# A change to a kernel

A Trainium2 kernel in Tile for eight cores. Each change is traced through the code before it is run; then its result is given, and at the end why.

## The inputs

From the reference program:

~~~python
kernel_name = 'mk_rec_standalone_d1_rec_9885f0'
~~~

The reference program's inputs, by name, type and shape, before any split over the cores:

~~~text
r_inputs: bfloat16 [4096, 201, 64]
L0_rec_att_bn_gamma: bfloat16 [192]
L0_rec_att_bn_beta: bfloat16 [192]
L0_rec_att_bn_mean: bfloat16 [192]
L0_rec_att_bn_var: bfloat16 [192]
L0_rec_att_W1: bfloat16 [192, 128]
L0_rec_att_b1: bfloat16 [128]
L0_rec_att_W2: bfloat16 [128, 64]
L0_rec_att_b2: bfloat16 [64]
L0_rec_att_W3: bfloat16 [64, 1]
L0_rec_att_b3: bfloat16 [1]
L0_rec_din_bn_gamma: bfloat16 [128]
L0_rec_din_bn_beta: bfloat16 [128]
L0_rec_din_bn_mean: bfloat16 [128]
L0_rec_din_bn_var: bfloat16 [128]
L0_rec_din_W1: bfloat16 [128, 200]
L0_rec_din_b1: bfloat16 [200]
L0_rec_din_W2: bfloat16 [200, 80]
L0_rec_din_b2: bfloat16 [80]
L0_rec_f_W: bfloat16 [80, 1]
L0_rec_f_b: bfloat16 [1]
~~~

## The kernel

This version passes the check below. Lines that stand in the diff are not repeated here, as marked.

~~~python
from contextlib import ExitStack
import concourse.tile as tile
from concourse import bass, mybir
from concourse import dve_ops
BF = mybir.dt.bfloat16
F32 = mybir.dt.float32
ALU = mybir.AluOpType
ACTF = mybir.ActivationFunctionType
ENG = mybir.EngineType
NB = 512
BLK = 32
NBLK = NB // BLK
SL = 50
IB = 25
NI = NBLK * IB
CH = 4
NCH = NI // CH
G = 2
# ... lines 19 to 24 stand in the diff
def col(v):
    return v.rearrange("(p o) -> p o", o=1)
def kernel(tc, ins, outs):
    nc = tc.nc
    x = ins["r_inputs"]
    P = {k[len("L0_rec_"):]: v for k, v in ins.items() if k != "r_inputs"}
    out = outs[0]
    with ExitStack() as es:
        es.enter_context(nc.allow_non_contiguous_dma(reason="small parameter vectors"))
        es.enter_context(nc.allow_low_precision(reason="bf16 activations"))
# ... lines 35 to 168 stand in the diff
                                    pattern=[[-4, 16]], channel_multiplier=1)
            nc.gpsimd.affine_select(out=m, in_=m, compare_op=ALU.is_ge, fill=0.0, base=3,
                                    pattern=[[4, 16]], channel_multiplier=-1)
        b2f = cst.tile([128, 1], F32, name="b2f")
# ... lines 173 to 215 stand in the diff
                k = i // IB
                e = min((c + 1) * CH, (k + 1) * IB)
# ... lines 218 to 274 stand in the diff
                                in1=a[:].rearrange("p i r -> p (i r)").unsqueeze(2).to_broadcast([128, SL, 16]),
                                op=ALU.mult)
                mas[k] = m
# ... lines 278 to 362 stand in the diff
            inc = co.remote_dma_broadcast_einops(every[:], y[:], remote_sem=recv, repeat="R p f -> S p R f")
            co.wait_inc(recv, inc, acquire=[every[:]])
        nc.sync.dma_start(out=out[:, :].rearrange("(p f) o -> p (f o)", p=1), in_=every[:].rearrange("p r f -> p (r f)"))
~~~

## The check

Each version is built for the chip and then run in the instruction-level simulator with its race detector on. The run must end, and the outputs must be finite and agree with the reference within bounds. A version can fail by a data race, a semaphore race, a deadlock, NaN or inf, wrong values, a read of memory that it has not written, or a refusal by the build. The simulator fills memory that was never written with NaN and refuses most reads of bytes that still belong to an earlier tile. Tile gives a tile its slot at its first write; tiles of one tag take their slots in the order in which the code first writes them, while other ready work may be reordered; a deadlock over slots is found when the kernel is built.

## Change 1, to the kernel above

~~~diff
--- before.py
+++ after.py
@@ -19,6 +19,7 @@
 EPS = 0.001
 SLOPE = 0.0003
 XTB = 7
+SHARE = (1, 0, None)
 BIG = 3.4028234663852886e38
 def input_shard_spec():
     return {"r_inputs": (("core_a", "core_b", "hbm"), None, None)}
@@ -35,134 +36,131 @@
         cst = es.enter_context(tc.sbuf_pool(name="cst", bufs=1))
         xnp = es.enter_context(tc.sbuf_pool(name="xn", bufs=11))
         xtp = es.enter_context(tc.sbuf_pool(name="xt", bufs=XTB))
-        h1p = es.enter_context(tc.sbuf_pool(name="h1", bufs=5))
+        h1p = es.enter_context(tc.sbuf_pool(name="h1", bufs=6))
         h2p = es.enter_context(tc.sbuf_pool(name="h2", bufs=4))
         aip = es.enter_context(tc.sbuf_pool(name="ai", bufs=2))
         map_ = es.enter_context(tc.sbuf_pool(name="ma", bufs=3))
         psp = es.enter_context(tc.psum_pool(name="psp", bufs=1))
-        p1 = psp.tile([128, 4, 512], F32, name="p1")
+        p1 = [psp.tile([128, 512], F32, name=f"p1{q}") for q in range(4)]
         p2 = psp.tile([128, 2, 512], F32, name="p2")
-        zw = psp.tile([128, 2, 512], F32, name="zw")
+        zw = [psp.tile([128, 512], F32, name=f"zw{r}") for r in range(2)]
+        es.enter_context(tc.manual_schedule(engines={ENG.PE, ENG.Activation, ENG.DVE, ENG.Pool}))
         xn, xt = [None] * NBLK, [None] * NBLK
         def xsrc(k):
             return x[k * BLK:(k + 1) * BLK, 0:200, :].rearrange("b (j s) d -> b j (s d)", j=4)
-        xt[0] = xtp.tile([128, IB, 128], BF, name="xt")
-        xn[0] = xnp.tile([128, SL * 64], BF, name="xn")
-        cuts = [0, 8, 16, 25]
-        for a, b in zip(cuts, cuts[1:]):
-            nc.sync.dma_start(out=xn[0][:, a * 128:b * 128], in_=xsrc(0)[:, :, a * 128:b * 128])
         def load(k):
             xn[k] = xnp.tile([128, SL * 64], BF, name="xn")
             nc.sync.dma_start(out=xn[k][:], in_=xsrc(k))
         def flip(k):
             xt[k] = xtp.tile([128, IB, 128], BF, name="xt")
             nc.sync.dma_start_transpose(out=xt[k][:], in_=xn[k][:])
-        vr = cst.tile([4, 192], BF, name="vr")
+        def row(v):
+            return v.rearrange("(o p) -> o p", o=1)
+        def twice(v):
+            return v.unsqueeze(0).to_broadcast([2] + list(v.shape))
+        cuts = [0, 8, 16, IB]
+        pieces = list(zip(cuts, cuts[1:]))
+        xn0 = [cst.tile([128, b - a, 128], BF, name=f"xn0{a}") for a, b in pieces]
+        xt0 = [cst.tile([128, b - a, 128], BF, name=f"xt0{a}") for a, b in pieces]
+        def load0(q):
+            a, b = pieces[q]
+            nc.sync.dma_start(out=xn0[q][:].rearrange("p i q -> p (i q)"), in_=xsrc(0)[:, :, a * 128:b * 128])
+        vgv = cst.tile([2, 192], BF, name="vgv")
+        vbm = cst.tile([2, 192], BF, name="vbm")
         w1 = cst.tile([128, 3, 128], BF, name="w1")
         news = cst.tile([128, 4, 64], BF, name="news")
-        nc.scalar.dma_start(out=vr[3:4, :], in_=P["att_bn_var"].rearrange("(o p) -> o p", o=1))
-        nc.gpsimd.dma_start(out=vr[0:1, :], in_=P["att_bn_gamma"].rearrange("(o p) -> o p", o=1))
-        nc.scalar.dma_start(out=w1[0:64], in_=P["att_W1"].rearrange("(c p) h -> p c h", p=64))
-        nc.gpsimd.dma_start(out=vr[1:2, :], in_=P["att_bn_beta"].rearrange("(o p) -> o p", o=1))
-        nc.scalar.dma_start(out=w1[64:128], in_=P["att_W1"].rearrange("(c p) h -> p c h", p=64))
-        nc.gpsimd.dma_start(out=vr[2:3, :], in_=P["att_bn_mean"].rearrange("(o p) -> o p", o=1))
+        b1 = cst.tile([65, 128], BF, name="b1")
+        nc.scalar.dma_start(out=vgv[1:2, :], in_=row(P["att_bn_var"]))
+        nc.gpsimd.dma_start(out=vgv[0:1, :], in_=row(P["att_bn_gamma"]))
+        load0(0)
+        for r in range(2):
+            nc.scalar.dma_start(out=w1[r * 64:(r + 1) * 64], in_=P["att_W1"].rearrange("(c p) h -> p c h", p=64))
+        nc.gpsimd.dma_start(out=vbm[0:1, :], in_=row(P["att_bn_beta"]))
+        nc.gpsimd.dma_start(out=vbm[1:2, :], in_=row(P["att_bn_mean"]))
+        load0(1)
         nc.scalar.dma_start(out=news[:], in_=x[:, 200, :].rearrange("(n p) d -> p n d", p=128))
+        load0(2)
         nc.scalar.preload_act_table_set("sigmoid_and_others")
-        load(1)
-        load(2)
-        b1 = cst.tile([128, 1], BF, name="b1")
-        nc.scalar.dma_start(out=b1[:], in_=col(P["att_b1"]))
-        w2 = cst.tile([128, 64], BF, name="w2")
-        nc.scalar.dma_start(out=w2[:], in_=P["att_W2"][:, :])
-        b2 = cst.tile([128, 1], BF, name="b2")
-        w3 = cst.tile([128, 1], BF, name="w3")
-        for r in range(2):
-            nc.scalar.dma_start(out=b2[r * 64:(r + 1) * 64, :], in_=col(P["att_b2"]))
-            nc.scalar.dma_start(out=w3[r * 64:(r + 1) * 64, :], in_=P["att_W3"][:, :])
-        b3 = cst.tile([128, 1], BF, name="b3")
-        nc.scalar.dma_start(out=b3[:], in_=P["att_b3"].rearrange("(o q) -> o q", o=1).to_broadcast([128, 1]))
-        flip(1)
-        for k in range(3, XTB):
+        for k in range(1, XTB):
             load(k)
-            flip(k - 1)
+            if k > 1:
+                flip(k - 1)
         ident = cst.tile([128, 128], BF, name="ident")
         nc.vector.memset(ident[:], 1.0)
         nc.gpsimd.affine_select(out=ident[:], in_=ident[:], compare_op=ALU.is_equal, fill=0.0, base=0,
                                 pattern=[[-1, 128]], channel_multiplier=1)
+        nc.gpsimd.dma_start(out=b1[64:65, :], in_=row(P["att_b1"]))
         half = cst.tile([128, 3], F32, name="half")
         nc.vector.memset(half[:], -0.5)
         mask = cst.tile([128, 16], BF, name="mask")
         nc.vector.memset(mask[:], 1.0)
-        for q, (a, b) in enumerate(zip(cuts, cuts[1:])):
-            for (c0, c1, bank, eng) in ((a, min(b, a + 8), q, q % 2), (a + 8, b, 3, 1)):
-                if c1 <= c0:
-                    continue
-                pt = p1[:, bank, :].bitcast(BF).rearrange("p (i q) -> p i q", q=128)
-                for i in range(c0, c1):
-                    nc.tensor.transpose(pt[:, i - c0, :], xn[0][:, i * 128:(i + 1) * 128], ident[:])
-                if eng:
-                    nc.scalar.copy(out=xt[0][:, c0:c1, :], in_=pt[:, 0:c1 - c0, :])
-                else:
-                    nc.vector.tensor_copy(out=xt[0][:, c0:c1, :], in_=pt[:, 0:c1 - c0, :])
-        pv = zw[:, 0, 0:64].bitcast(BF)
-        for c in range(3):
-            for r in range(2):
-                nc.tensor.transpose(pv[r * 64:(r + 1) * 64, 4 * c:4 * c + 4], vr[:, c * 64:(c + 1) * 64],
-                                    ident[0:4, 0:4])
+        newst = cst.tile([65, NB + BLK], BF, name="newst")
+        nc.vector.memset(newst[0:64, NB:NB + BLK], 0.0)
+        nc.vector.memset(newst[64:65, :], 1.0)
+        def flip0(q):
+            n = pieces[q][1] - pieces[q][0]
+            if q < 2:
+                pt = p1[2 + q][:].bitcast(BF).rearrange("p (i q) -> p i q", q=128)
+            else:
+                pt = p2[:].rearrange("p a f -> p (a f)").bitcast(BF).rearrange("p (i q) -> p i q", q=128)
+            for i in range(n):
+                nc.tensor.transpose(pt[:, i, :], xn0[q][:, i, :], ident[:])
+            (nc.vector.tensor_copy if q == 1 else nc.scalar.copy)(out=xt0[q][:], in_=pt[:, 0:n, :])
+        pv = zw[0][:, 0:64].bitcast(BF)
         av = cst.tile([128, 3, 4], F32, name="av")
-        nc.vector.tensor_copy(out=av[:], in_=pv[:, 0:12].rearrange("p (c q) -> p c q", q=4))
+        def columns(v, o):
+            for c in range(3):
+                for r in range(2):
+                    nc.tensor.transpose(pv[r * 64:(r + 1) * 64, 4 * c + o:4 * c + o + 2], v[:, c * 64:(c + 1) * 64],
+                                        ident[0:2, 0:2])
+            nc.vector.tensor_copy(out=av[:, :, o:o + 2],
+                                  in_=pv[:, 0:12].rearrange("p (c q) -> p c q", q=4)[:, :, o:o + 2])
+        columns(vgv, 0)
         ve = cst.tile([128, 3], F32, name="ve")
-        nc.vector.tensor_scalar(out=ve[:], in0=av[:, :, 3], scalar1=EPS, scalar2=None, op0=ALU.add)
-        sc = cst.tile([128, 3], F32, name="sc")
-        nc.gpsimd.tensor_tensor(out=sc[:], in0=ve[:], in1=half[:], op=ALU.pow)
-        nc.vector.tensor_mul(out=sc[:], in0=sc[:], in1=av[:, :, 0])
+        nc.vector.tensor_scalar(out=ve[:], in0=av[:, :, 1], scalar1=EPS, scalar2=None, op0=ALU.add)
+        rs_ = [cst.tile([128, 2], F32, name="rs0"), cst.tile([128, 1], F32, name="rs1")]
+        nc.gpsimd.tensor_tensor(out=rs_[0][:], in0=ve[:, 0:2], in1=half[:, 0:2], op=ALU.pow)
+        nc.gpsimd.tensor_tensor(out=rs_[1][:], in0=ve[:, 2:3], in1=half[:, 2:3], op=ALU.pow)
+        flip0(0)
+        wg = cst.tile([128, 3, 128], F32, name="wg")
+        for c in (1, 0):
+            nc.vector.tensor_scalar(out=wg[:, c, :], in0=w1[:, c, :], scalar1=av[:, c, 0:1], scalar2=None, op0=ALU.mult)
+        columns(vbm, 2)
         tb = cst.tile([128, 128], F32, name="tb")
-        nc.vector.tensor_scalar(out=tb[:], in0=w1[:, 1, :], scalar1=sc[:, 1:2], scalar2=None, op0=ALU.mult)
+        nc.vector.tensor_scalar(out=tb[:], in0=wg[:, 1, :], scalar1=rs_[0][:, 1:2], scalar2=None, op0=ALU.mult)
         aw = cst.tile([128, 128], BF, name="aw")
-        nc.vector.scalar_tensor_tensor(out=aw[:], in0=w1[:, 0, :], scalar=sc[:, 0:1], in1=tb[:], op0=ALU.mult, op1=ALU.subtract)
-        bw = cst.tile([64, 128], BF, name="bw")
-        nc.vector.scalar_tensor_tensor(out=bw[:], in0=w1[0:64, 2, :], scalar=sc[0:64, 2:3], in1=tb[0:64, :], op0=ALU.mult, op1=ALU.add)
-        sh = cst.tile([128, 3], F32, name="sh")
-        nc.vector.tensor_mul(out=sh[:], in0=sc[:], in1=av[:, :, 2])
-        nc.vector.tensor_sub(out=sh[:], in0=av[:, :, 1], in1=sh[:])
-        w1f = cst.tile([64, 3, 128], F32, name="w1f")
-        nc.gpsimd.tensor_copy(out=w1f[:], in_=w1[0:64])
-        newst = cst.tile([64, NB], BF, name="newst")
-        pn = p2[0:64, 0, 0:256].bitcast(BF)
-        for n in range(4):
-            nc.tensor.transpose(pn[:, n * 128:(n + 1) * 128], news[:, n, :], ident[:])
-        nc.vector.tensor_copy(out=newst[:], in_=pn)
-        pc0 = zw[:, 1, 0:1]
-        for c in range(3):
-            nc.tensor.matmul(pc0, w1f[:, c, :], sh[0:64, c:c + 1], start=c == 0, stop=c == 2)
-        const = cst.tile([128, 1], F32, name="const")
-        nc.vector.tensor_add(out=const[:], in0=pc0, in1=b1[:])
-        pc = p2[:, 1, :]
-        nc.tensor.matmul(pc, bw[:], newst[:], start=True, stop=True)
-        ccx = cst.tile([128, NBLK, BLK, 4], F32, name="ccx")
-        pcv = pc.rearrange("h (k b) -> h k b", b=BLK)
-        nc.vector.tensor_scalar(out=ccx[:, 0], in0=pcv[:, 0, :].unsqueeze(2).to_broadcast([128, BLK, 4]),
-                                scalar1=const[:, 0:1], scalar2=None, op0=ALU.add)
-        nc.scalar.activation(out=ccx[:, 1:].rearrange("h k b j -> h (k b) j"),
-                             in_=pc[:, BLK:].unsqueeze(2).to_broadcast([128, NB - BLK, 4]),
-                             func=ACTF.Identity, bias=const[:, 0:1])
-        chl = cst.tile([128, NBLK, 4, BLK], BF, name="chl")
-        ce = cst.tile([128, NBLK, 128], BF, name="ce")
-        for q, (a, b) in enumerate(((0, 1), (1, 8), (8, 16))):
-            v = nc.vector if q == 0 else nc.gpsimd
-            for r in range(2):
-                v.tensor_copy(out=chl[:, a:b, 2 * r, :], in_=ccx[:, a:b, :, 0])
-                v.tensor_sub(out=chl[:, a:b, 2 * r + 1, :], in0=ccx[:, a:b, :, 0], in1=chl[:, a:b, 2 * r, :])
-            pe_ = zw[:, q % 2, :].bitcast(BF).rearrange("p (k h) -> p k h", h=128)
-            for k in range(a, b):
-                nc.tensor.transpose(pe_[:, k - a, :], chl[:, k].rearrange("h a b -> h (a b)"), ident[:])
-            (nc.vector.tensor_copy if q == 0 else nc.scalar.copy)(out=ce[:, a:b, :], in_=pe_[:, 0:b - a, :])
-        i32 = cst.tile([128, 32], F32, name="i32")
-        nc.vector.tensor_reduce(out=i32[:], in_=ident[:].rearrange("p (q b) -> p b q", q=4), op=ALU.add,
-                                axis=mybir.AxisListType.X)
+        nc.vector.scalar_tensor_tensor(out=aw[:], in0=wg[:, 0, :], scalar=rs_[0][:, 0:1], in1=tb[:],
+                                       op0=ALU.mult, op1=ALU.subtract)
+        sc = cst.tile([64, 3], F32, name="sc")
+        nc.vector.tensor_mul(out=sc[:, 0:2], in0=rs_[0][0:64, :], in1=av[0:64, 0:2, 0])
+        nc.vector.tensor_mul(out=sc[:, 2:3], in0=rs_[1][0:64, :], in1=av[0:64, 2:3, 0])
+        bw = cst.tile([65, 128], BF, name="bw")
+        nc.vector.scalar_tensor_tensor(out=bw[0:64, :], in0=w1[0:64, 2, :], scalar=sc[:, 2:3], in1=tb[0:64, :],
+                                       op0=ALU.mult, op1=ALU.add)
+        sh = cst.tile([64, 3], F32, name="sh")
+        shb = cst.tile([64, 3], BF, name="shb")
+        nc.vector.tensor_mul(out=sh[:], in0=sc[:], in1=av[0:64, :, 3])
+        nc.vector.tensor_sub(out=shb[:], in0=av[0:64, :, 2], in1=sh[:])
+        i32 = cst.tile([128, 32], BF, name="i32")
+        nc.gpsimd.tensor_add(out=i32[:], in0=ident[:, 0:32], in1=ident[:, 64:96])
         ind = cst.tile([128, CH, 32, 4], BF, name="ind")
         for i in range(CH):
             nc.gpsimd.tensor_copy(out=ind[:, i, :, :], in_=i32[:].unsqueeze(2).to_broadcast([128, 32, 4]))
+        pn = zw[1][0:64, 0:256].bitcast(BF)
+        for n in range(4):
+            nc.tensor.transpose(pn[:, n * 128:(n + 1) * 128], news[:, n, :], ident[:])
+        nc.scalar.copy(out=newst[0:64, 0:NB], in_=pn)
+        flip0(1)
+        w2 = cst.tile([128, 64], BF, name="w2")
+        b2 = cst.tile([128, 1], BF, name="b2")
+        w3 = cst.tile([128, 1], BF, name="w3")
+        b3 = cst.tile([128, 1], BF, name="b3")
+        nc.gpsimd.dma_start(out=w2[:], in_=P["att_W2"][:, :])
+        for r in range(2):
+            nc.gpsimd.dma_start(out=b2[r * 64:(r + 1) * 64, :], in_=col(P["att_b2"]))
+        for r in range(2):
+            nc.gpsimd.dma_start(out=w3[r * 64:(r + 1) * 64, :], in_=P["att_W3"][:, :])
+        nc.gpsimd.dma_start(out=b3[:], in_=P["att_b3"].rearrange("(o q) -> o q", o=1).to_broadcast([128, 1]))
         for r in range(2):
             m = mask[r * 64:(r + 1) * 64, :]
             nc.gpsimd.affine_select(out=m, in_=m, compare_op=ALU.is_ge, fill=0.0, base=0,
@@ -173,43 +171,80 @@
         nc.gpsimd.tensor_copy(out=b2f[:], in_=b2[:])
         b3f = cst.tile([128, 1], F32, name="b3f")
         nc.gpsimd.tensor_copy(out=b3f[:], in_=b3[:])
+        CCG = ((0, 1), (1, 4), (4, 16))
+        ccx = [cst.tile([128, b - a, BLK * 4], F32, name=f"ccx{a}") for a, b in CCG]
+        ce = [cst.tile([128, 4, 128], BF, name=f"ce{q}") for q in range(4)]
+        pc = zw[0]
+        def cc_of(k):
+            q = [q for q, (a, b) in enumerate(CCG) if a <= k < b][0]
+            return ccx[q][:, k - CCG[q][0], :]
+        def batch_part():
+            for c in range(3):
+                nc.tensor.matmul(zw[1][64:65, 256:384], shb[:, c:c + 1], w1[0:64, c, :], start=c == 0, stop=c == 2)
+            nc.vector.tensor_add(out=bw[64:65, :], in0=zw[1][64:65, 256:384], in1=b1[64:65, :])
+            nc.tensor.matmul(pc[:], bw[:], newst[:, 0:NB], start=True, stop=True)
+            spread(0, nc.vector.tensor_copy)
+        def spread(q, copy):
+            a, b = CCG[q]
+            copy(out=ccx[q][:].rearrange("h k (b j) -> h (k b) j", j=4),
+                 in_=pc[:, a * BLK:b * BLK].unsqueeze(2).to_broadcast([128, (b - a) * BLK, 4]))
+        def by_rows(q, bank, copy):
+            for k in range(4 * q, 4 * q + 4):
+                for r in range(2):
+                    nc.tensor.matmul(bank[r * 64:(r + 1) * 64, (k - 4 * q) * 128:(k - 4 * q + 1) * 128],
+                                     newst[:, k * BLK:k * BLK + 64], bw[:], start=True, stop=True)
+            copy(out=ce[q][:].rearrange("p k h -> p (k h)"), in_=bank)
         dv = cst.tile([64, 4, 2], BF, name="dv")
-        for q, n in enumerate(("gamma", "beta", "mean", "var")):
-            nc.gpsimd.dma_start(out=dv[:, q, :], in_=P["din_bn_" + n].rearrange("(c p) -> p c", p=64))
         d1 = cst.tile([64, 2, 200], BF, name="d1")
-        nc.gpsimd.dma_start(out=d1[:], in_=P["din_W1"].rearrange("(c p) h -> p c h", p=64))
         db1 = cst.tile([1, 200], BF, name="db1")
-        nc.gpsimd.dma_start(out=db1[:], in_=P["din_b1"].rearrange("(o p) -> o p", o=1))
         d2 = cst.tile([100, 2, 80], BF, name="d2")
-        nc.gpsimd.dma_start(out=d2[:], in_=P["din_W2"].rearrange("(c p) h -> p c h", p=100))
         db2 = cst.tile([1, 80], BF, name="db2")
-        nc.gpsimd.dma_start(out=db2[:], in_=P["din_b2"].rearrange("(o p) -> o p", o=1))
         fw = cst.tile([80, 1], BF, name="fw")
-        nc.gpsimd.dma_start(out=fw[:], in_=P["f_W"][:, :])
         fb = cst.tile([1, 1], BF, name="fb")
-        nc.gpsimd.dma_start(out=fb[:], in_=col(P["f_b"]))
         dvv = cst.tile([64, 2], F32, name="dvv")
-        nc.gpsimd.tensor_scalar(out=dvv[:], in0=dv[:, 3, :], scalar1=EPS, scalar2=1.0, op0=ALU.add, op1=ALU.mult)
         dsc = cst.tile([64, 2], F32, name="dsc")
-        nc.gpsimd.tensor_tensor(out=dsc[:], in0=dvv[:], in1=half[0:64, 0:2], op=ALU.pow)
-        nc.gpsimd.tensor_mul(out=dsc[:], in0=dsc[:], in1=dv[:, 0, :])
         dsh = cst.tile([64, 2], F32, name="dsh")
-        nc.gpsimd.tensor_mul(out=dsh[:], in0=dsc[:], in1=dv[:, 2, :])
-        nc.gpsimd.tensor_sub(out=dsh[:], in0=dv[:, 1, :], in1=dsh[:])
         d1f = cst.tile([64, 2, 200], F32, name="d1f")
-        nc.gpsimd.tensor_copy(out=d1f[:], in_=d1[:])
         du = cst.tile([128, 200], BF, name="du")
         dn = cst.tile([64, 200], BF, name="dn")
-        nc.gpsimd.tensor_scalar(out=du[0:64, :], in0=d1[:, 0, :], scalar1=dsc[:, 0:1], scalar2=1.0, op0=ALU.mult, op1=ALU.mult)
-        nc.gpsimd.tensor_scalar(out=dn[:], in0=d1[:, 1, :], scalar1=dsc[:, 1:2], scalar2=1.0, op0=ALU.mult, op1=ALU.mult)
-        nc.gpsimd.dma_start(out=du[64:128, :], in_=du[0:64, :])
         ones = cst.tile([1, NB], BF, name="ones")
-        nc.gpsimd.memset(ones[:], 1.0)
         fbf = cst.tile([1, 1], F32, name="fbf")
-        nc.gpsimd.tensor_copy(out=fbf[:], in_=fb[:])
         bd1 = cst.tile([1, 200], BF, name="bd1")
+        def din_load():
+            for q, n in enumerate(("gamma", "beta", "mean", "var")):
+                nc.gpsimd.dma_start(out=dv[:, q, :], in_=P["din_bn_" + n].rearrange("(c p) -> p c", p=64))
+            nc.gpsimd.dma_start(out=d1[:], in_=P["din_W1"].rearrange("(c p) h -> p c h", p=64))
+            nc.gpsimd.dma_start(out=db1[:], in_=row(P["din_b1"]))
+            nc.gpsimd.dma_start(out=d2[:], in_=P["din_W2"].rearrange("(c p) h -> p c h", p=100))
+            nc.gpsimd.dma_start(out=db2[:], in_=row(P["din_b2"]))
+            nc.gpsimd.dma_start(out=fw[:], in_=P["f_W"][:, :])
+            nc.gpsimd.dma_start(out=fb[:], in_=col(P["f_b"]))
+        def din_fold():
+            nc.gpsimd.tensor_scalar(out=dvv[:], in0=dv[:, 3, :], scalar1=EPS, scalar2=1.0, op0=ALU.add, op1=ALU.mult)
+            nc.gpsimd.tensor_tensor(out=dsc[:], in0=dvv[:], in1=half[0:64, 0:2], op=ALU.pow)
+            nc.gpsimd.tensor_mul(out=dsc[:], in0=dsc[:], in1=dv[:, 0, :])
+            nc.gpsimd.tensor_mul(out=dsh[:], in0=dsc[:], in1=dv[:, 2, :])
+            nc.gpsimd.tensor_sub(out=dsh[:], in0=dv[:, 1, :], in1=dsh[:])
+            nc.gpsimd.tensor_copy(out=d1f[:], in_=d1[:])
+            nc.gpsimd.tensor_scalar(out=du[0:64, :], in0=d1[:, 0, :], scalar1=dsc[:, 0:1], scalar2=1.0,
+                                    op0=ALU.mult, op1=ALU.mult)
+            nc.gpsimd.tensor_scalar(out=dn[:], in0=d1[:, 1, :], scalar1=dsc[:, 1:2], scalar2=1.0,
+                                    op0=ALU.mult, op1=ALU.mult)
+            nc.gpsimd.dma_start(out=du[64:128, :], in_=du[0:64, :])
+            nc.gpsimd.memset(ones[:], 1.0)
+            nc.gpsimd.tensor_copy(out=fbf[:], in_=fb[:])
         ust = cst.tile([128, NB], BF, name="ust")
         h1s, h2s, mas = {}, {}, {}
+        def xt_ap(k, rs, i, n):
+            if k:
+                return xt[k][rs, i:i + n, :]
+            q = [q for q, (a, b) in enumerate(pieces) if a <= i < b][0]
+            return xt0[q][rs, i - cuts[q]:i - cuts[q] + n, :]
+        def xn_ap(k, rs, i):
+            if k:
+                return xn[k][rs, i * 128:(i + 1) * 128]
+            q = [q for q, (a, b) in enumerate(pieces) if a <= i < b][0]
+            return xn0[q][rs, i - cuts[q], :]
         def segs(c):
             i = c * CH
             while i < (c + 1) * CH:
@@ -218,57 +253,52 @@
                 yield k, i - k * IB, e - i, i - c * CH
                 i = e
         def l1(c):
-            ss = list(segs(c))
-            act = {0: 1, 1: 0, 2: None}[c % 3]
-            pb = [p1[:, (c % 2) * 2 + r, :] for r in range(2)]
-            for k, i0, n, o in ss:
+            for k, i0, n, o in segs(c):
                 for r in range(2):
                     rs = slice(r * 64, (r + 1) * 64)
-                    nc.tensor.matmul(pb[r][:, o * 128:(o + n) * 128], aw[rs, :], xt[k][rs, i0:i0 + n, :],
-                                     start=True, stop=act != r)
-                if act is not None:
-                    rs = slice(act * 64, (act + 1) * 64)
-                    nc.tensor.matmul(pb[act][:, o * 128:(o + n) * 128], ce[rs, k, :], ind[rs, 0:n, :, :],
+                    nc.tensor.matmul(p1[(c % 2) * 2 + r][:, o * 128:(o + n) * 128], aw[rs, :], xt_ap(k, rs, i0, n),
+                                     start=True, stop=SHARE[c % 3] != r)
+        def l1_out(c):
+            act = SHARE[c % 3]
+            pb = [p1[(c % 2) * 2 + r] for r in range(2)]
+            hr = [h1p.tile([128, CH * 128], BF, name=f"h1{r}") for r in range(2)]
+            h1s[c] = hr
+            if act is not None:
+                rs = slice(act * 64, (act + 1) * 64)
+                for k, i0, n, o in segs(c):
+                    nc.tensor.matmul(pb[act][:, o * 128:(o + n) * 128], ce[k // 4][rs, k % 4, :], ind[rs, 0:n, :, :],
                                      start=False, stop=True)
-            h = h1p.tile([128, 2, CH * 128], BF, name="h1")
-            h1s[c] = h
-            def addrelu(o_ap, i_ap, k, n):
-                nc.vector.custom_op(
-                    dve_ops.TENSOR_ADD_SAT,
-                    out=o_ap.rearrange("p (i q) -> p i q", q=128), in0=i_ap.rearrange("p (i q) -> p i q", q=128),
-                    in1=ccx[:, k].rearrange("h b j -> h (b j)").unsqueeze(1).to_broadcast([128, n, 128]),
-                    s0=BIG, s1=0.0)
-            if act is None and len(ss) == 1:
-                b0 = (c % 2) * 2
-                addrelu(h[:].rearrange("p r f -> p (r f)"), p1[:, b0:b0 + 2, :].rearrange("p r f -> p (r f)"),
-                        ss[0][0], 2 * CH)
-                return
             for r in range(2):
                 if act == r:
-                    nc.scalar.activation(out=h[:, r, :], in_=pb[r], func=ACTF.Relu)
-                else:
-                    for k, i0, n, o in ss:
-                        sl = slice(o * 128, (o + n) * 128)
-                        addrelu(h[:, r, sl], pb[r][:, sl], k, n)
+                    nc.scalar.activation(out=hr[r][:], in_=pb[r][:], func=ACTF.Relu)
+                    continue
+                for k, i0, n, o in segs(c):
+                    sl = slice(o * 128, (o + n) * 128)
+                    nc.vector.custom_op(
+                        dve_ops.TENSOR_ADD_SAT,
+                        out=hr[r][:, sl].rearrange("p (i q) -> p i q", q=128),
+                        in0=pb[r][:, sl].rearrange("p (i q) -> p i q", q=128),
+                        in1=cc_of(k).unsqueeze(1).to_broadcast([128, n, 128]), s0=BIG, s1=0.0)
         def l2(cs):
             for q, c in enumerate(cs):
                 for r in range(2):
-                    nc.tensor.matmul(p2[r * 64:(r + 1) * 64, q, :], w2[:], h1s[c][:, r, :], start=True, stop=True)
+                    nc.tensor.matmul(p2[r * 64:(r + 1) * 64, q, :], w2[:], h1s[c][r][:], start=True, stop=True)
             h = h2p.tile([128, G, CH * 128], BF, name="h2")
             nc.scalar.activation(out=h[:, 0:len(cs), :], in_=p2[:, 0:len(cs), :], func=ACTF.Relu, bias=b2f[:, 0:1])
             for q, c in enumerate(cs):
                 h2s[c] = h[:, q, :]
+        ais = {}
         def l3(gi):
             k, i = divmod(gi, IB)
             c, o = divmod(gi, CH)
             for r in range(2):
                 rs = slice(r * 64, (r + 1) * 64)
-                nc.tensor.matmul(zw[:, r, i:i + 1], h2s[c][rs, o * 128:(o + 1) * 128], w3[rs, :],
+                nc.tensor.matmul(zw[r][:, i:i + 1], h2s[c][rs, o * 128:(o + 1) * 128], w3[rs, :],
                                  start=i == 0, stop=True, skip_group_check=True)
             if i == IB - 1:
                 a = aip.tile([128, IB, 2], F32, name="ai")
-                nc.scalar.activation(out=a[:].rearrange("p i r -> p r i"), in_=zw[:, :, 0:IB], func=ACTF.Sigmoid,
-                                     bias=b3f[:, 0:1])
+                for r in range(2):
+                    nc.scalar.activation(out=a[:, :, r], in_=zw[r][:, 0:IB], func=ACTF.Sigmoid, bias=b3f[:, 0:1])
                 m = map_.tile([128, SL, 16], BF, name="ma")
                 v = nc.vector if k == NBLK - 1 else nc.gpsimd
                 v.tensor_tensor(out=m[:], in0=mask[:].unsqueeze(1).to_broadcast([128, SL, 16]),
@@ -278,85 +308,117 @@
         def wsum(k, i):
             for r in range(2):
                 rs = slice(r * 64, (r + 1) * 64)
-                nc.tensor.matmul(zw[:, r, 64:96], xn[k][rs, i * 128:(i + 1) * 128],
-                                 mas[k][rs, 2 * i:2 * i + 2, :],
+                nc.tensor.matmul(zw[r][:, 64:96], xn_ap(k, rs, i), mas[k][rs, 2 * i:2 * i + 2, :],
                                  start=i == 0 and k == NBLK - 1, stop=i == IB - 1, skip_group_check=True)
             if i == IB - 1:
-                for r in range(2):
-                    rs = slice(r * 64, (r + 1) * 64)
-                    nc.vector.tensor_copy(
-                        out=ust[rs, k * BLK:(k + 1) * BLK].rearrange("d (r b) -> d r b", r=2),
-                        in_=zw[rs, :, 64 + 16 * r:80 + 16 * r])
+                for par in range(2):
+                    rs = slice(par * 64, (par + 1) * 64)
+                    for r in range(2):
+                        o = k * BLK + 16 * r
+                        nc.vector.tensor_copy(out=ust[rs, o:o + 16], in_=zw[r][rs, 64 + 16 * par:80 + 16 * par])
         a1 = cst.tile([100, 2, NB], BF, name="a1")
         t1 = cst.tile([100, 2, NB], F32, name="t1")
         a2 = cst.tile([80, NB], BF, name="a2")
         y = cst.tile([1, NB], BF, name="y")
         def din_bias():
             for c in range(2):
-                nc.tensor.matmul(p1[0:1, 3, 0:200], dsh[:, c:c + 1], d1f[:, c, :], start=c == 0, stop=c == 1)
-            nc.vector.tensor_add(out=bd1[:], in0=p1[0:1, 3, 0:200], in1=db1[:])
+                nc.tensor.matmul(p1[3][0:1, 0:200], dsh[:, c:c + 1], d1f[:, c, :], start=c == 0, stop=c == 1)
+            nc.vector.tensor_add(out=bd1[:], in0=p1[3][0:1, 0:200], in1=db1[:])
         def din(lo, hi):
             s, n = slice(lo, hi), hi - lo
             for m in range(2):
                 ms = slice(m * 100, (m + 1) * 100)
-                pd = p1[0:100, m, 0:n]
+                pd = p1[m][0:100, 0:n]
                 nc.tensor.matmul(pd, bd1[:, ms], ones[:, s], start=True, stop=False)
-                nc.tensor.matmul(pd, dn[:, ms], newst[:, s], start=False, stop=False)
+                nc.tensor.matmul(pd, dn[:, ms], newst[0:64, s], start=False, stop=False)
                 nc.tensor.matmul(pd, du[:, ms], ust[:, s], start=False, stop=True)
-            pd = p1[0:100, 0:2, 0:n]
-            nc.vector.tensor_scalar(out=t1[:, :, s], in0=pd, scalar1=SLOPE, scalar2=None, op0=ALU.mult)
-            nc.vector.tensor_tensor(out=a1[:, :, s], in0=pd, in1=t1[:, :, s], op=ALU.max)
-            pd = p1[0:80, 2, 0:n]
+            for m in range(2):
+                pd = p1[m][0:100, 0:n]
+                nc.vector.tensor_scalar(out=t1[:, m, s], in0=pd, scalar1=SLOPE, scalar2=None, op0=ALU.mult)
+                nc.vector.tensor_tensor(out=a1[:, m, s], in0=pd, in1=t1[:, m, s], op=ALU.max)
+            pd = p1[2][0:80, 0:n]
             nc.tensor.matmul(pd, db2[:], ones[:, s], start=True, stop=False)
             for m in range(2):
                 nc.tensor.matmul(pd, d2[:, m, :], a1[:, m, s], start=False, stop=m == 1)
             nc.vector.tensor_scalar(out=t1[0:80, 0, s], in0=pd, scalar1=SLOPE, scalar2=None, op0=ALU.mult)
             nc.vector.tensor_tensor(out=a2[:, s], in0=pd, in1=t1[0:80, 0, s], op=ALU.max)
-            nc.tensor.matmul(p1[0:1, 3, 0:n], fw[:], a2[:, s], start=True, stop=True)
-            nc.scalar.activation(out=y[:, s], in_=p1[0:1, 3, 0:n], func=ACTF.Sigmoid, bias=fbf[:, 0:1])
+            nc.tensor.matmul(p1[3][0:1, 0:n], fw[:], a2[:, s], start=True, stop=True)
+            nc.scalar.activation(out=y[:, s], in_=p1[3][0:1, 0:n], func=ACTF.Sigmoid, bias=fbf[:, 0:1])
         zp = wp = 0
         ready = {}
         rnd = 0
-        biased = False
         flipped = XTB - 1
-        with tc.manual_schedule(engines={ENG.PE, ENG.Activation, ENG.DVE}):
-            while wp < NI:
-                g = rnd * G
-                while flipped < min(NBLK, (g * CH) // IB + XTB):
-                    if flipped + 1 < NBLK:
-                        load(flipped + 1)
-                    flip(flipped)
-                    flipped += 1
-                for c in range(g, min(g + G, NCH)):
-                    l1(c)
-                cs = [c for c in range(g - G, g) if 0 <= c < NCH]
+        def gates(lim):
+            nonlocal zp
+            for _ in range(10):
+                if zp == NI or zp // CH >= lim or (zp % IB == 0 and wp < (zp // IB - 1) * IB):
+                    return
+                l3(zp)
+                zp += 1
+                if zp % IB == 0:
+                    ready[zp // IB - 1] = rnd
+                    return
+        def sums(late):
+            nonlocal wp
+            for _ in range(25 if late else 10):
+                if wp == NI or not ready.get(wp // IB, rnd) + (0 if late else 1) < rnd:
+                    return
+                wsum(*divmod(wp, IB))
+                wp += 1
+                if wp % IB == 0:
+                    if wp == NI - IB:
+                        din(0, NB - BLK)
+                    return
+        while wp < NI:
+            g = rnd * G
+            late = g >= NCH
+            while flipped < min(NBLK, (g * CH) // IB + XTB):
+                if flipped + 1 < NBLK:
+                    load(flipped + 1)
+                flip(flipped)
+                flipped += 1
+            if rnd == 0:
+                l1(0)
+                batch_part()
+                by_rows(0, zw[1][:], nc.scalar.copy)
+                flip0(2)
+                l1_out(0)
+                l1(1)
+                l1_out(1)
+                spread(1, nc.scalar.copy)
+                by_rows(1, p2[:, 0, :], nc.scalar.copy)
+                by_rows(2, p2[:, 1, :], nc.scalar.copy)
+                rnd += 1
+                continue
+            if rnd == 2:
+                spread(2, nc.scalar.copy)
+                by_rows(3, zw[1][:], nc.scalar.copy)
+            if rnd == 6:
+                din_load()
+            if rnd == 12:
+                din_fold()
+            if g < NCH:
+                l1(g)
+                l1_out(g)
+            cs = [c for c in range(g - G, g) if 0 <= c < NCH]
+            if late:
                 if cs:
                     l2(cs)
-                if g >= NCH and not biased:
+                if cs and cs[-1] == NCH - 1:
                     din_bias()
-                    biased = True
-                n = 0
-                while wp < NI and ready.get(wp // IB, rnd) + 1 < rnd and n < 12:
-                    wsum(*divmod(wp, IB))
-                    wp += 1
-                    n += 1
-                    if wp % IB == 0:
-                        if wp == NI - IB:
-                            assert biased
-                            din(0, NB - BLK)
-                        break
-                n = 0
-                while zp < NI and zp // CH < g - G and n < 12:
-                    if zp % IB == 0 and wp < (zp // IB - 1) * IB:
-                        break
-                    l3(zp)
-                    zp += 1
-                    n += 1
-                    if zp % IB == 0:
-                        ready[zp // IB - 1] = rnd
-                        break
-                rnd += 1
-            din(NB - BLK, NB)
+            lim = g - G if late else g - 2 * G
+            if zp // IB < min(zp + 9, lim * CH) // IB:
+                sums(late)
+                gates(lim)
+            else:
+                gates(lim)
+                sums(late)
+            if not late:
+                l1(g + 1)
+                l1_out(g + 1)
+                l2(cs)
+            rnd += 1
+        din(NB - BLK, NB)
         every = cst.tile([1, 8, NB], BF, name="every")
         with tc.collective(replica_groups=[list(range(8))], shared_outs=[every[:]], sems=1) as co:
             (recv,) = co.sems
~~~

### Trace

1. Hunks in order.
- Constants: `SHARE = (1, 0, None)` is added.
- Pools and PSUM: h1 becomes two tags (`h10`, `h11`) of 6 slots. p1 is split into 4 one-bank tiles and zw into 2, while p2 keeps 2 banks, so 8 banks in all. `manual_schedule` now opens early and includes Pool.
- Block 0 moves to `xn0`/`xt0` pieces. `vr` becomes `vgv` and `vbm`.
- Folding: `wg`, `rs_`, a 65-row `bw`, and `newst` of [65, 544]. `ce` is now built by `by_rows`.
- `l1` is split into `l1` and `l1_out`.
- l3, wsum and din use the split banks.
- Main loop: new `gates` and `sums` with 10 items a trip (12 before), new order, and l2 now last in the round.

2. Parameter fold. `vgv` rows are gamma and var, and `columns(vgv, 0)` fills av columns 0 and 1. `vbm` rows are beta and mean, filling columns 2 and 3. `ve` reads column 1, `sc` column 0, and `shb` is column 2 minus sc times column 3: consistent. The 2-byte transposes write pairs starting at 4c+o with o 0 or 2, so every pair is an aligned word, the form the Trainium skill's PSUM page calls exact. `wg[:, 2]` is never written and never read.

3. `by_rows`. lhsT is `newst[:, k*32:k*32+64]`, 65x64. For k = 15 it reaches column 544, and `memset(newst[0:64, NB:NB + BLK], 0.0)` and `memset(newst[64:65, :], 1.0)` cover that. `i32` is now 1 only at p = b and p = 64+b, so the rows belonging to block k+1 are multiplied by zero and are finite. `bw[64:65]` is written in `batch_part` before its first matmul read. Closed.

4. Block 0 pieces. `flip0(0)` and `flip0(1)` put 8 transposes of 128 bf16 into one 2 KiB bank each. `flip0(2)` puts 9 into p2, 8 in bank 0 and 1 in bank 1. Cuts 8 and 16 are multiples of CH, so no `xt_ap` slice crosses a piece.

5. `l1`/`l1_out` on a seam chunk. Chunk 6 has segments (k=0, i0=24, n=1, o=0) and (k=1, i0=0, n=3, o=1), with `SHARE[0] = 1`. In p1[1], `l1` issues columns 0:128 with start=True, then columns 128:512 with start=True. Only afterwards does `l1_out` issue `ce` over 0:128 with start=False. By the Trainium skill's PSUM page a first matmul clears the bits of the whole bank in the quadrants it writes. So the bits of 0:128 are clear, and the `ce` matmul overwrites the `aw` product instead of adding. The old loop finished each segment's `ce` before the next start. On a chip, item 24, r=1, loses its x term: finite wrong gates. The same happens at chunks 12, 18, 31 and so on. On a chip this is a fault of values, whose size against the bounds is not known.

6. zw bits. wsum has no start before the last block and relies on l3(k+1, 0) clearing between wsum(k-1) and wsum(k). When zp stands at a multiple of 25 the branch is `gates` first, so the clear comes before wsum(k, 0). The guard `wp < (zp // IB - 1) * IB` holds it until wsum(k-1) is complete. Closed for order, but that guard can stall zp. Does the stall outrun the 4 h2 slots?

7. Rounds by hand, with g = 2·rnd and lim·CH = 8·rnd − 16.
- zp: rnd 3: 8; 4: 16; 5: 24; 6: 25 (ready[0]=6); 7: 35; 8: 45; 9: 50 (ready[1]=9).
- wsum(0) needs ready+1 < rnd, so rnd 8: 10; 9: 20; 10: 25.
- rnd 10: zp = 50, and 2 < min(59, 64)//25 = 2 is false, so gates go first. wp = 20 < 25, so zp stalls.
- rnd 11: 60; 12: 70; 13: 75 (ready[2]=13), with sums first in rnd 13, so wp = 50.
- rnd 14: 85; 15: 95; 16: 100 (ready[3]=16). wsum(2) runs in 15, 16 and 17. rnd 17: gates first, wp = 70 < 75, stall.
- rnd 18: 110; 19: 120; 20: 125 (ready[4]=20), wp = 100. rnd 21: 135; 22: 145; 23: 150.
- wsum(4): rnd 22: 110; 23: 120; 24: 125. rnd 24: gates first, wp = 120 < 125, stall.
So 50 items pass per 7 rounds while l1 and l2 advance 56. The lag grows by 6 each time.

8. h2 slots. `l2(cs)` in round r writes the pair of chunks 2r−2 and 2r−1. In rnd 17 the pair is 32/33, whose slot belonged to 24/25. Chunk 25 holds items 100 to 103, issued in rnd 18. Activation waits there, but PE in rnd 18 reaches `gates` after l1(36) only. p1[0] and p1[1] were released by the outputs of chunk 34, ahead of the wait on ScalarE. No cycle in that round.

9. Rnd 23, g = 46: `l2([44, 45])`. The h2 tile is the 23rd (index 22) and takes the slot of index 18, pair 36/37. Chunk 37 holds items 148 to 151. zp is 150 after rnd 23, so items 150 and 151 are unread. Rnd 24 issues no l3, so they are read in rnd 25. Therefore the ScalarE `activation(out=h[...], in_=p2[...])` of rnd 23 waits for PE's l3(151) in rnd 25.

10. Does PE get there? In rnd 24 PE issues l1(48), the sums and l1(49). Their p1 banks were released by outputs of chunks 46 and 47, which precede the stalled activation. Then comes `l2([46, 47])`, whose matmuls write p2[:, 0] and p2[:, 1]. These must wait for the rnd 23 activation to read p2. PE is in `manual_schedule`, so rnd 25's l3 cannot move ahead of them. The chain is: activation 44/45 waits for l3(151); l3(151) stands behind l2(46/47) on PE; l2(46/47) waits for activation 44/45. That is a cycle.

11. Can anything break it? `h2p` keeps `bufs=4`. l3 reads `h2s[c]`, so the pair's tile is held until its last reader. p2 is one pair deep with no second buffer. Pool and SP are not in the cycle. The old loop allowed 12 items a trip, so 25 items took 3 trips too, but it ran sums before gates in every round. With gates first, the guard costs a whole extra round.

12. Other places. h1: at most chunks g−2 to g+1 are live, 4 of 6 slots. xt: flip(k_cur+6) reuses the slot of block k_cur−1, whose l1 reads are already issued. din and the collective keep their order: `din_bias` follows the last l2.

13. Ranking. The slot cycle of steps 9 and 10 follows from fixed program order, so it holds on every schedule and would be met when the kernel is built. The fault of step 5 would show only in a run, after the build. The forecast is a deadlock over the h2 slots.

Verdict before the run: it deadlocks (chance of passing: 5 in 100).

### Result

The version deadlocked.

~~~text
concourse.bass_interp.DeadlockException: Deadlock detected!
Tile h2_1468 (needed by I-1469, InstActivation from kernel.py::287) is waiting for a slot of tag 'h2' (without tag= or offset=, a tile's tag is its name) of pool 'h2' (bufs=4); all of that tag's slots are held by h2_1259, h2_1307, h2_1351, h2_1414.
Tile xt_1718 (needed by I-1719, InstDmaTransposeAnt from kernel.py::56) is waiting for a slot of tag 'xt' (without tag= or offset=, a tile's tag is its name) of pool 'xt' (bufs=7); all of that tag's slots are held by xt_1045, xt_1200, xt_1355, xt_1506, xt_562, xt_723, xt_890.
If the tiles on a line above must be live at the same time, raise bufs= for their tag or give some of them another tag.
Core 0, ins I-1476, InstActivation from kernel.py::273 deadlocked waiting for instruction I-1469, InstActivation from kernel.py::287 to start in instruction I-1476
Core 0, ins I-1496, InstActivation from kernel.py::273 deadlocked waiting for instruction I-1476, InstActivation from kernel.py::273 to start in instruction I-1496
Core 0, ins I-1497, InstCustomDveAnt from kernel.py::277 deadlocked waiting for instruction I-1476, InstActivation from kernel.py::273 to start in instruction I-1497
Core 0, ins I-1498, InstMatmult from kernel.py::285 deadlocked waiting for instruction I-1469, InstActivation from kernel.py::287 to complete in instruction I-1498
Core 0, ins I-1499, InstMatmult from kernel.py::285 deadlocked waiting for instruction I-1469, InstActivation from kernel.py::287 to complete in instruction I-1499
Core 0, ins I-1499, InstMatmult from kernel.py::285 deadlocked waiting for instruction I-1498, InstMatmult from kernel.py::285 to start in instruction I-1499
Core 0, ins I-1500, InstMatmult from kernel.py::285 deadlocked waiting for instruction I-1498, InstMatmult from kernel.py::285 to start in instruction I-1500
Core 0, ins I-1501, InstMatmult from kernel.py::285 deadlocked waiting for instruction I-1
~~~

## Trying a fix

Steps 9 and 10: h2_1468's I-1469 holds I-1498's p2. Step 7's gates-first stall causes it; a repair can finish the held-up block's sums first. Step 5's cleared bits can be cured by one start per bank in `l1`. The message is cut at I-1501.

~~~diff
--- before.py
+++ after.py
@@ -258,5 +258,5 @@
                     rs = slice(r * 64, (r + 1) * 64)
                     nc.tensor.matmul(p1[(c % 2) * 2 + r][:, o * 128:(o + n) * 128], aw[rs, :], xt_ap(k, rs, i0, n),
-                                     start=True, stop=SHARE[c % 3] != r)
+                                     start=o == 0, stop=SHARE[c % 3] != r, skip_group_check=True)
         def l1_out(c):
             act = SHARE[c % 3]
@@ -268,5 +268,5 @@
                 for k, i0, n, o in segs(c):
                     nc.tensor.matmul(pb[act][:, o * 128:(o + n) * 128], ce[k // 4][rs, k % 4, :], ind[rs, 0:n, :, :],
-                                     start=False, stop=True)
+                                     start=False, stop=True, skip_group_check=True)
             for r in range(2):
                 if act == r:
@@ -408,5 +408,5 @@
                     din_bias()
             lim = g - G if late else g - 2 * G
-            if zp // IB < min(zp + 9, lim * CH) // IB:
+            if wp < (zp // IB - 1) * IB or zp // IB < min(zp + 9, lim * CH) // IB:
                 sums(late)
                 gates(lim)
~~~

Recounted, 25 items take three rounds; zp is at most 8 behind lim * CH, below the 16 that four h2 slots allow. Every l3(k+1, 0) still falls between wsum(k-1) and wsum(k). On seam chunks the second segment finds clear bits and overwrites, then `ce` adds to both. No slot or space is added. The risk is a fault in the rewritten prologue that the deadlock hid; a pass is more likely than not. Chance of passing: 80 in 100.

The patched version passed the check.

The pass confirms that the three edits together build and give right values; no run tested either repair alone, and the patched version was not run on a chip. The order test cures the slot cycle, and the single start cures the cleared bits. At held-up boundaries `sums` now precedes `gates`; `skip_group_check=True` gives up the group check on these matmuls. "25 items take three rounds" is false for blocks 0 and 8: `lim` stretches them over rounds 3 to 6 and 28 to 31.

## Why change 1 failed

A tile's slot is free only after its last use, here its last reader. That reader must not stand on an in-order queue behind work that waits for the slot's next writer. Before the change, sums ran ahead of gates in every round, so the guard met a block already finished, and 25 items per three rounds kept pace with 24.

For the second fault, the PSUM page of the Trainium skill gives the rule: a first matmul clears the bits of its whole bank in the quadrants that it writes, and a later matmul without that flag overwrites where the bit is clear. Each segment's `ce` used to precede the next start.

On a chip. The build stops while the instructions are being ordered, so no program exists and nothing reaches a chip.

The trace in hindsight. The forecast of a deadlock was right. Steps 9 and 10 decided it, and step 7's count of `zp` and `wp` holds on recount. Step 1's 10 items a trip and its l2 last in the round are false once `g` reaches `NCH`: there `sums` may take 25 items, and `l2(cs)` runs before `sums` and `gates`. The deadlock falls before those rounds. The result settles that the stall outruns four h2 slots, the doubt left by step 6, and that the cycle is met at build, as step 13 said. Step 5's second fault follows from the code but never ran, since the build stopped first; the patched version removes it together with the stall, so its effect on the values stays unmeasured.

To carry over. When a software-pipelined loop gets new per-round quotas or a new order of stages, run producer and consumer counters by hand until a guard stalls one, and compare the lag with the slots of the tile between them. Then see whether the reader that frees a slot stands on its in-order queue behind work waiting for that slot's writer.
